# A change to a kernel

A Trainium2 kernel in raw Bass. Each change is traced through the code before it is run; then its result is given, and at the end why.

## The inputs

From the reference program:

~~~python
kernel_name = 'mk_gnn_preln_d4_gnn_r8_a684e5'
~~~

The reference program's inputs, by name, type and shape:

~~~text
x: float32 [12500, 32]
src: int32 [400000]
dst: int32 [400000]
edge_attr_16: float32 [400000, 16]
edge_weight: float32 [400000]
L0_gnn_W1f: float32 [80, 64]
L0_gnn_b1f: float32 [64]
L0_gnn_W2f: float32 [64, 32]
L0_gnn_b2f: float32 [32]
L0_gnn_W1b: float32 [80, 64]
L0_gnn_b1b: float32 [64]
L0_gnn_W2b: float32 [64, 32]
L0_gnn_b2b: float32 [32]
L0_gnn_W1n: float32 [64, 64]
L0_gnn_b1n: float32 [64]
L0_gnn_W2n: float32 [64, 32]
L0_gnn_b2n: float32 [32]
L2_gnn_eps: float32 [1]
L3_gnn_W1: float32 [32, 64]
L3_gnn_b1: float32 [64]
L3_gnn_W2: float32 [64, 32]
L3_gnn_b2: float32 [32]
~~~

## The kernel

This version passes the check below. Parts that the changes do not touch are left out, as marked.

~~~python
from contextlib import ExitStack
import numpy as np
import concourse.bass as bass
from concourse import mybir
F32 = mybir.dt.float32
BF16 = mybir.dt.bfloat16
FP8 = mybir.dt.float8e4
I32 = mybir.dt.int32
ALU = mybir.AluOpType
ACT = mybir.ActivationFunctionType
AX = mybir.AxisListType.X
P = 128
# ... lines 13 to 32 left out
def build(nc, a, out, n_nodes, n_edges):
# ... lines 34 to 40 left out
    SPANS = max(NC // SPAN_CHUNKS, 1)
    BLOCKS = -(-n_nodes // P)
    assert BLOCKS % 2 == 0 and BLOCKS * CHUNK <= BANK
# ... lines 44 to 47 left out
    RECORDS = BLOCKS * STRIDE
    assert CAPACITY <= 256 or n_nodes < 12500
    PIECES = max(d for d in range(1, 8) if BLOCKS % d == 0)
    PIECE = BLOCKS // PIECES
# ... lines 52 to 70 left out
    counts = [dram(f"counts{lo}", [hi - lo, P, BLOCKS, SPAN // 4]) for lo, hi in HALVES]
    local_table = dram("local_table", [BLOCKS, P, DEEP * SPANS * 2])
    row_edges = dram("row_edges", [P, 1])
    worst_rank = dram("worst_rank", [P, CHUNK])
    feats = [dram(f"feats{n}", [BLOCKS * P, D]) for n in range(4)]
# ... lines 76 to 81 left out
    with ctx:
        def sb(name, shape, dt=F32, c=ctx):
            return c.enter_context(nc.sbuf_tensor(name, shape, dt))
        def sem(name, c=ctx):
            return c.enter_context(nc.semaphore(name))
# ... lines 87 to 97 left out
        before = sb("before", [P, P])
# ... lines 99 to 124 left out
        emptied = sem("emptied")
        with ExitStack() as c:
# ... lines 127 to 130 left out
            z_ready, filled, made, v = (sem(n) for n in ("z_ready", "filled", "made", "const_v"))
            IOTAS = 3 + (SPANS > 1)
            with nc.Block() as block:
# ... lines 134 to 170 left out
                def _(sp):
# ... lines 172 to 175 left out
                    tails = [(pre_dst[n_nodes:n_nodes + P], P)] + [(t[n_nodes:BLOCKS * P], D) for t in feats] * (BLOCKS * P > n_nodes)
# ... lines 177 to 179 left out
                    sp.dma_start(records[0:RECORDS].rearrange("(p b r) c -> p b (r c)", p=P, b=BLOCKS),
                                 empty.ap().bitcast(F32).to_broadcast([P, BLOCKS, STRIDE // P * WORDS])).then_inc(emptied, DMA)
        with ExitStack() as c:
# ... lines 183 to 198 left out
            loaded, v, stored, back, spanned, based = (
                sem(n) for n in ("idx_loaded", "idx_v", "idx_stored", "idx_back", "idx_spanned", "idx_based"))
            HEAD = (SPANS - 1) * SPAN_CHUNKS
            with nc.Block() as block:
# ... lines 203 to 230 left out
                def _(dve):
# ... lines 232 to 236 left out
                    step(nc.vector.tensor_reduce(chunk_low[:, :], by_chunk, AX, ALU.min))
                    step(nc.vector.tensor_reduce(chunk_high[:, :], by_chunk, AX, ALU.max))
                    step(nc.vector.tensor_copy(src_f[:, :, :], src_i[:, :, :]))
                    step(nc.vector.tensor_copy(src_t[:, :, :], src_f[:, :, :].rearrange("g p t -> g t p")))
                    step(nc.vector.tensor_reduce(low[:, :], chunk_low[:, :], AX, ALU.min))
                    step(nc.vector.tensor_reduce(high[:, :], chunk_high[:, :], AX, ALU.max))
# ... lines 243 to 247 left out
                    for row, out_, op in ((low_row, span_low, ALU.min), (high_row, span_high, ALU.max)):
                        if HEAD:
                            step(nc.vector.tensor_reduce(out_[:, 0:SPANS - 1], row[:, 0:HEAD].rearrange("o (s c) -> o s c", s=SPANS - 1), AX, op))
                        step(nc.vector.tensor_reduce(out_[:, SPANS - 1:SPANS], row[:, HEAD:NC], AX, op))
# ... lines 252 to 258 left out
                    step(nc.vector.tensor_reduce(widest_span[:, :], span_high[:, :], AX, ALU.max))
# ... lines 260 to 271 left out
                    step(nc.vector.tensor_reduce(widest[:, :], extent[:, :], AX, ALU.max))
# ... lines 273 to 277 left out
        def layernorm(step, act_done, dve_ready, n, t):
            mean, var, xc, sq = t
            step(nc.vector.tensor_reduce(mean[:, :], x[:, :, :], AX, ALU.add))
# ... lines 281 to 283 left out
            step(nc.vector.tensor_reduce(var[:, :], sq[:, :, :], AX, ALU.add))
# ... lines 285 to 299 left out
        with ExitStack() as c:
# ... lines 301 to 308 left out
            w_in, v, ready, rooted, s_cols, s_tr, s_feat, s_mm, s_out, s_st = (sem(n) for n in names)
            with nc.Block() as block:
                @block.sync
                def _(sp):
# ... lines 313 to 315 left out
                    with sp.Fori(0, TURNS) as i:
                        sp.wait_ge(s_out, i * 2 + 2)
                        for n, table in enumerate((pre_src, pre_dst)):
                            sp.dma_start(table[0:n_nodes].rearrange("(p j) f -> p j f", p=LANES)[:, bass.ds(i * QUAD, QUAD)],
# ... lines 320 to 322 left out
                def _(dve):
                    step = Chain(dve, v)
                    layernorm(step, rooted, ready, 1, t)
                    with dve.Fori(0, TURNS) as i:
                        nc.vector.tensor_copy(cols[:, :, :], h[:, bass.ds(i * QUAD, QUAD), :]).then_inc(s_cols, 1)
# ... lines 328 to 352 left out
        def node_mlp(tag, given, k, w1, b1, w2, fn, taken):
            with ExitStack() as c:
# ... lines 355 to 364 left out
                w_in, s_cols, s_tr, s_feat, s_hid, s_act, s_mm, s_out, s_turn = (sem(f"{tag}_{n}") for n in names)
                with nc.Block() as block:
# ... lines 367 to 372 left out
                    def _(dve):
                        with dve.Fori(0, TURNS) as i:
                            nc.vector.tensor_copy(cols[:, :, :], given[:, bass.ds(i * QUAD, QUAD), :]).then_inc(s_cols, 1)
# ... lines 376 to 378 left out
                            nc.vector.tensor_copy(taken[:, bass.ds(i * QUAD, QUAD), :],
# ... lines 380 to 403 left out
        def window_rows(sp, table, base):
            return table[bass.ds(base, WINDOW)]
        def fetch_base(eng, g):
            at = base_row[0:1, g:g + 1] if isinstance(g, int) else base_row[0:1, bass.ds(g, 1)]
            return eng.value_load(at, min_val=0, max_val=n_nodes - 1)
        def at_group(table, g):
            return table[g] if isinstance(g, int) else table[bass.ds(g, 1)].rearrange("o p t -> (o p) t")
        def row_group(table, g, first=0, count=TILES):
            flat = table.rearrange("g t p -> g (t p)")
            one = flat[g:g + 1] if isinstance(g, int) else flat[bass.ds(g, 1)]
# ... lines 414 to 420 left out
        def merge_steps(dve, s, count, cols, row, same, earlier, twin, away, to_row, rest=6):
# ... lines 422 to 427 left out
            add(nc.vector.tensor_reduce(twin[:, :], earlier[:, :, :], AX, ALU.add), 3)
# ... lines 429 to 431 left out
        def general_sum(c, tag, table, total, width, weights):
# ... lines 433 to 443 left out
            p_merged = c.enter_context(nc.psum_tensor(f"{tag}_g_p", [P, BANK], F32))
            g_got, g_added = sem(f"{tag}_g_got"), sem(f"{tag}_g_added")
            g_in, g_step, g_merged, g_copied, g_free, g_turn = stage = [
                sem(f"{tag}_g_{n}", c) for n in ("in", "step", "merged", "copied", "free", "turn")]
            loads = 4 if weights is not None else 3
            steps = 8 if weights is not None else 7
            def sync(sp):
                with sp.Fori(0, NG) as g:
                    for m in range(CHUNKS):
                        part = slice(m * CHUNK, (m + 1) * CHUNK)
                        sp.wait_ge(g_free, g * CHUNKS + (m + 1))
                        sp.dma_start(src_i[:, :], at_group(a["src"], g)[:, part]).then_inc(g_in, DMA)
                        sp.dma_start(cols[:, :], at_group(dst_cols, g)[:, part]).then_inc(g_in, DMA)
                        sp.dma_start(flat(same_row[:, :, :]), row_group(dst_rows, g, m * CHUNK, CHUNK)).then_inc(g_in, DMA)
                        if weights is not None:
                            sp.dma_start(wgt[:, :], at_group(weights, g)[:, part]).then_inc(g_in, DMA)
            def gpsimd(pool):
                pool.sem_inc(g_free, 1)
                with pool.Fori(0, NG) as g:
                    for m in range(CHUNKS):
                        n = g * CHUNKS + m
                        pool.wait_ge(g_in, n * (loads * DMA) + loads * DMA)
                        pool.sem_inc(g_turn, 1)
                        for t in range(CHUNK):
                            nc.gpsimd.indirect_dma_start(
                                out=got[:, t, 0:D], out_offset=None, in_=table,
                                in_offset=bass.IndirectOffsetOnAxis(ap=src_i[:, t:t + 1], axis=0)).then_inc(g_got, DMA)
                        pool.wait_ge(g_copied, n + 1)
                        pool.sem_inc(g_turn, 1)
                        for t in range(CHUNK):
                            nc.gpsimd.indirect_dma_start(
                                out=total, out_offset=bass.IndirectOffsetOnAxis(ap=to_row[:, t:t + 1], axis=0),
                                in_=merged[:, t, :], in_offset=None, compute_op=ALU.add).then_inc(g_added, DMA)
                            pool.wait_ge(g_added, n * (CHUNK * DMA) + (t + 1) * DMA)
                            pool.sem_inc(g_turn, 1)
                        pool.sem_inc(g_free, 1)
            def vector(dve):
                with dve.Fori(0, NG) as g:
                    for m in range(CHUNKS):
                        n = g * CHUNKS + m
                        dve.wait_ge(g_in, n * (loads * DMA) + loads * DMA)
                        nc.vector.memset(got[:, :, D:D + 1], 1.0).then_inc(g_step, 1)
                        merge_steps(dve, g_step, n * steps + 1, cols[:, :], same_row, same, earlier, twin, away, to_row)
                        if weights is not None:
                            dve.wait_ge(g_got, n * (CHUNK * DMA) + CHUNK * DMA)
                            nc.vector.tensor_tensor(got[:, :, 0:D], got[:, :, 0:D],
                                                    wgt[:, :].unsqueeze(2).to_broadcast([P, CHUNK, D]), ALU.mult).then_inc(g_step, 1)
                        dve.wait_ge(g_merged, n + 1)
                        nc.vector.tensor_copy(merged[:, :, :], p_merged[:, 0:CHUNK * width].rearrange(
                            "p (t w) -> p t w", t=CHUNK)).then_inc(g_copied, 1)
            def tensor(pe):
                with pe.Fori(0, NC) as n:
                    pe.wait_ge(g_got, n * (CHUNK * DMA) + CHUNK * DMA)
                    pe.wait_ge(g_step, n * steps + steps)
                    for t in range(CHUNK):
                        last = nc.tensor.matmul(p_merged[:, t * width:(t + 1) * width], same[:, t, :],
                                                got[:, t, 0:width], start=True, stop=True)
                    last.then_inc(g_merged, 1)
            def scalar(act):
                act.sem_inc(g_turn, 1)
            return sync, gpsimd, vector, tensor, scalar, stage
        def weighted_sum(tag, table, total, weights):
            with ExitStack() as c:
                LOADS = 3
                src_i = [sb(f"{tag}_src{k}", [P, TILES], I32, c=c) for k in range(2)]
                local = [sb(f"{tag}_local{k}", [P, TILES], c=c) for k in range(2)]
                wgt = [sb(f"{tag}_wgt{k}", [P, TILES], c=c) for k in range(2)]
                got = [sb(f"{tag}_got{k}", [P, TILES, D], c=c) for k in range(2)]
                hot = [sb(f"{tag}_hot{k}", [P, TILES, WINDOW], c=c) for k in range(2)]
                old = [sb(f"{tag}_old{k}", [WINDOW, D], c=c) for k in range(2)]
                new = [sb(f"{tag}_new{k}", [WINDOW, D], c=c) for k in range(2)]
                p_sum = [c.enter_context(nc.psum_tensor(f"{tag}_p{k}", [WINDOW, BANK], F32)) for k in range(2)]
                s_got = [sem(f"{tag}_got{k}") for k in range(2)]
                s_in, s_hot, s_summed, s_used, s_old = ([sem(f"{tag}_{n}{k}", c) for k in range(2)]
                                                       for n in ("in", "hot", "summed", "used", "old"))
                s_stored, s_turn = sem(f"{tag}_stored", c), sem(f"{tag}_turn", c)
                BIN = DEEP * SPANS
                RING = 5 if SPANS % 5 == 0 else 2
                place = [sb(f"{tag}_place{k}", [P, DEEP, SPANS, 2], c=c) for k in range(2)]
                place_b = [sb(f"{tag}_place_b{k}", [P, DEEP, SPANS, 2], BF16, c=c) for k in range(2)]
# ... lines 524 to 532 stand in the diff
                g_sync, g_gpsimd, g_vector, g_tensor, g_scalar, g_stage = general_sum(c, tag, table, total, D, weights)
                half = BLOCKS // 2
                assert half <= PAIRS or n_nodes < 12500
                KEPT = len(HALVES) * DMA
                BOTH = min(half, PAIRS)
                with nc.Block() as block:
                    @block.sync
                    def _(sp):
                        def load(k, g, i):
                            sp.wait_ge(s_summed[k], i + 1)
                            sp.dma_start(src_i[k][:, :], at_group(a["src"], g)).then_inc(s_in[k], DMA)
                            sp.dma_start(local[k][:, :], at_group(local_cols, g)).then_inc(s_in[k], DMA)
                            sp.dma_start(wgt[k][:, :], at_group(weights, g)).then_inc(s_in[k], DMA)
                        def add_window(k, g, i):
                            base = fetch_base(sp, g)
                            rows = window_rows(sp, total, base)
                            sp.dma_start(old[k][:, :], rows).then_inc(s_old[k], DMA)
                            sp.wait_ge(s_used[k], i + 2)
                            sp.dma_start(rows, new[k][:, :]).then_inc(s_stored, DMA)
                            sp.wait_ge(s_stored, (g + 1) * DMA)
                            sp.sem_inc(s_turn, 1)
                        def load_block(k, b, turn):
                            sp.wait_ge(s_to, (turn + 1) * SPANS)
                            table = local_table[b] if isinstance(b, int) else local_table[bass.ds(b % BLOCKS, 1)].rearrange("o p n -> (o p) n")
                            sp.dma_start(place[k][:, :, :, :].rearrange("p d s w -> p (d s w)"), table).then_inc(s_place[k], DMA)
                        def fast():
                            load(0, 0, 0)
                            load_block(0, 0, 0)
                            with sp.Fori(0, BOTH) as i:
                                for k in range(2):
                                    load(1 - k, i * 2 + (k + 1), i + k)
                                    load_block(1 - k, i * 2 + (k + 1), i * 2 + (k + 1))
                                    add_window(k, i * 2 + k, i)
                            if BOTH < half:
                                with sp.Fori(BOTH, half) as i:
                                    for k in range(2):
                                        load_block(1 - k, i * 2 + (k + 1), i * 2 + (k + 1))
                            if BOTH < PAIRS:
                                with sp.Fori(BOTH, PAIRS) as i:
                                    for k in range(2):
                                        load(1 - k, i * 2 + (k + 1), i + k)
                                        add_window(k, i * 2 + k, i)
                            add_window(0, NG - 1, PAIRS)
                            sp.wait_ge(s_place[0], (half + 1) * DMA)
                            sp.wait_ge(s_most, 1)
                            sp.dma_start(row_edges, most[:, :]).then_inc(s_row_most, DMA)
                            sp.wait_ge(s_row_most, DMA)
                            sp.dma_start(row_most[:, :], row_edges.rearrange("p o -> o p")).then_inc(s_row_most, DMA)
                        both_paths(sp, all_fit, fast, lambda: g_sync(sp))
                    @block.gpsimd
                    def _(pool):
                        def gather(k, i):
                            pool.wait_ge(s_in[k], i * (LOADS * DMA) + LOADS * DMA)
                            pool.sem_inc(s_turn, 1)
                            for t in range(TILES):
                                nc.gpsimd.indirect_dma_start(
                                    out=got[k][:, t, :], out_offset=None, in_=table,
                                    in_offset=bass.IndirectOffsetOnAxis(ap=src_i[k][:, t:t + 1], axis=0)).then_inc(s_got[k], DMA)
                        def fast():
                            with pool.Fori(0, PAIRS) as i:
                                gather(0, i)
                                gather(1, i)
                            gather(0, PAIRS)
                        both_paths(pool, all_fit, fast, lambda: g_gpsimd(pool))
                    @block.vector
                    def _(dve):
                        def one_hot(k, i):
                            dve.wait_ge(s_in[k], i * (LOADS * DMA) + LOADS * DMA)
                            nc.vector.tensor_tensor(
                                hot[k][:, :, :], column[:, 0:WINDOW].unsqueeze(1).to_broadcast([P, TILES, WINDOW]),
                                local[k][:, :].unsqueeze(2).to_broadcast([P, TILES, WINDOW]), ALU.is_equal).then_inc(s_hot[k], 1)
                        def weigh(k, i):
                            dve.wait_ge(s_got[k], i * (TILES * DMA) + TILES * DMA)
                            nc.vector.tensor_tensor(got[k][:, :, :], got[k][:, :, :],
                                                    wgt[k][:, :].unsqueeze(2).to_broadcast([P, TILES, D]), ALU.mult).then_inc(s_hot[k], 1)
                        def add_old(k, i):
# ... lines 609 to 618 stand in the diff
                                place_b[k][:, :, :, 0:1].rearrange("p d s o -> p (d s) o").to_broadcast([P, BIN, P]), ALU.is_equal).then_inc(s_from, 1)
                            for s in range(SPANS):
                                dve.wait_ge(s_count, b * SPANS + (s + 1))
                                for d in range(DEEP):
                                    last = nc.vector.tensor_scalar(to_hot[(k * SPANS + s) % RING][:, d, :], column_b[:, :],
                                                                   place[k][:, d, s, 1:2], None, ALU.is_equal)
# ... lines 625 to 630 stand in the diff
                            with dve.Fori(0, BOTH) as i:
                                for k in range(2):
                                    weigh(k, i)
                                    one_hot(1 - k, i + k)
                                    one_hot_block(k, i * 2 + k, i)
                                    add_old(k, i)
                            if BOTH < half:
                                with dve.Fori(BOTH, half) as i:
                                    for k in range(2):
                                        one_hot_block(k, i * 2 + k, i)
                            if BOTH < PAIRS:
                                with dve.Fori(BOTH, PAIRS) as i:
                                    for k in range(2):
                                        weigh(k, i)
                                        one_hot(1 - k, i + k)
# ... lines 646 to 654 stand in the diff
                            step(nc.vector.tensor_copy(dense[:, :], held[:, :]))
                        def general():
                            nc.vector.tensor_copy(dense[:, :], all_fit[:, :])
                            g_vector(dve)
                        both_paths(dve, all_fit, fast, general)
                    @block.scalar
                    def _(act):
                        def copy_block(k, b, turn):
                            act.wait_ge(s_kept[k], turn * KEPT + KEPT)
                            for s in range(SPANS):
# ... lines 665 to 676 stand in the diff
                                for k in range(2):
                                    copy_block(k, i * 2 + k, i)
                            for k in range(2):
                                act.wait_ge(s_kept[k], (half + 1) * KEPT)
                        both_paths(act, all_fit, fast, lambda: g_scalar(act))
                    @block.tensor
                    def _(pe):
                        def sum_group(k, i):
                            pe.wait_ge(s_got[k], i * (TILES * DMA) + TILES * DMA)
                            pe.wait_ge(s_hot[k], i * 2 + 2)
                            pe.wait_ge(s_used[k], i + 1)
                            for t in range(TILES):
                                last = nc.tensor.matmul(p_sum[k][:, 0:D], hot[k][:, t, :], got[k][:, t, :],
                                                        start=t == 0, stop=t == TILES - 1)
                            last.then_inc(s_summed[k], 1)
                        def count_block(k, b):
                            pe.wait_ge(s_from, b * 2 + 2)
# ... lines 694 to 700 stand in the diff
                                last.then_inc(s_count, 1)
                        def fast():
                            pe.sem_inc(s_count, RING)
                            for k in range(2):
                                pe.sem_inc(s_summed[k], 1)
                            with pe.Fori(0, BOTH) as i:
                                for k in range(2):
                                    sum_group(k, i)
                                    count_block(k, i * 2 + k)
                            if BOTH < half:
                                with pe.Fori(BOTH, half) as i:
                                    for k in range(2):
                                        count_block(k, i * 2 + k)
                            if BOTH < PAIRS:
                                with pe.Fori(BOTH, PAIRS) as i:
                                    for k in range(2):
                                        sum_group(k, i)
# ... lines 718 to 724 stand in the diff
                parts = sb(f"{tag}_parts", [P, BLOCKS, SPLIT], BF16, c=c)
                piece = [sb(f"{tag}_piece{q}", [P, PIECE, SPAN], FP8, c=c) for q in range(PIECES)]
                wide = sb(f"{tag}_wide", [SPLIT, SPAN], c=c)
                QUARTERS = SPAN // P
                old = sb(f"{tag}_old", [P, QUARTERS, width], c=c)
                new = sb(f"{tag}_new", [P, QUARTERS, width], c=c)
                p_wide = c.enter_context(nc.psum_tensor(f"{tag}_p_wide", [SPLIT, SPAN], F32))
                p_node = c.enter_context(nc.psum_tensor(f"{tag}_p_node", [P, BANK], F32))
                s_piece = [sem(f"{tag}_piece{q}", c) for q in range(PIECES)]
                s_feat, s_parts, s_used, s_copied, s_node, s_old, s_new, s_stored, s_turn = stage = [
                    sem(f"{tag}_{n}", c) for n in ("feat", "parts", "used", "copied", "node", "old", "new", "stored", "turn")]
                g_sync, g_gpsimd, g_vector, g_tensor, g_scalar, g_stage = general_sum(c, tag, table[0:n_nodes], total, width, None)
                with nc.Block() as block:
                    @block.sync
                    def _(sp):
                        def fast():
                            sp.dma_start(feat[:, :, :], table.rearrange("(b p) f -> p b f", p=P)).then_inc(s_feat, DMA)
                            for span_table, (lo, hi) in zip(counts, HALVES):
                                with sp.Fori(lo, hi) as s:
                                    for q in range(PIECES):
                                        sp.wait_ge(s_used, s * PIECES + (q + 1))
                                        sp.dma_start(piece[q].ap().bitcast(F32), span_table[bass.ds(s - lo, 1), :, q * PIECE:(q + 1) * PIECE, :].rearrange(
                                            "o p b n -> (o p) b n")).then_inc(s_piece[q], DMA)
                        both_paths(sp, dense, fast, lambda: g_sync(sp))
                    @block.gpsimd
                    def _(pool):
                        both_paths(pool, dense, lambda: pool.sem_inc(s_turn, 1), lambda: g_gpsimd(pool))
                    @block.vector
                    def _(dve):
                        def fast():
                            step = Chain(dve, s_parts)
                            dve.wait_ge(s_feat, DMA)
                            for n in range(PARTS):
                                part = parts[:, :, n * D:(n + 1) * D]
                                step(nc.vector.tensor_copy(part, feat[:, :, :]))
                                if n < PARTS - 1:
                                    step(nc.vector.tensor_tensor(feat[:, :, :], feat[:, :, :], part, ALU.subtract))
                            step(nc.vector.memset(parts[:, :, PARTS * D:SPLIT], 1.0))
                            with dve.Fori(0, SPANS) as s:
                                dve.wait_ge(s_node, s + 1)
                                dve.wait_ge(s_old, s * DMA + DMA)
                                nc.vector.tensor_tensor(new[:, :, :], p_node[:, 0:QUARTERS * width].rearrange("p (q w) -> p q w", q=QUARTERS),
                                                        old[:, :, :], ALU.add).then_inc(s_new, 1)
                        both_paths(dve, dense, fast, lambda: g_vector(dve))
                    @block.scalar
                    def _(act):
                        def fast():
                            with act.Fori(0, SPANS) as s:
                                base = act.value_load(span_row[0:1, bass.ds(s, 1)], min_val=0, max_val=n_nodes - 1)
                                rows = total[bass.ds(base, SPAN)].rearrange("(q p) w -> p q w", p=P)
                                act.dma_start(old[:, :, :], rows).then_inc(s_old, DMA)
                                act.wait_ge(s_used, s * PIECES + 2 * PIECES)
                                nc.scalar.activation(wide[:, :], p_wide[:, :], ACT.Copy).then_inc(s_copied, 1)
                                act.wait_ge(s_new, s + 1)
                                act.dma_start(rows, new[:, :, :]).then_inc(s_stored, DMA)
                                act.wait_ge(s_stored, s * DMA + DMA)
                                act.sem_inc(s_turn, 1)
                        both_paths(act, dense, fast, lambda: g_scalar(act))
                    @block.tensor
                    def _(pe):
                        def fast():
                            pe.sem_inc(s_used, PIECES)
                            pe.wait_ge(s_parts, 2 * PARTS)
                            with pe.Fori(0, SPANS) as s:
                                for q in range(PIECES):
                                    pe.wait_ge(s_piece[q], s * DMA + DMA)
                                    pe.sem_inc(s_turn, 1)
                                    for b in range(PIECE):
                                        last = nc.tensor.matmul(p_wide[:, :], parts[:, q * PIECE + b, :], piece[q][:, b, :],
                                                                start=q == 0 and b == 0, stop=q == PIECES - 1 and b == PIECE - 1)
                                    last.then_inc(s_used, 1)
                                pe.wait_ge(s_copied, s + 1)
                                for q in range(QUARTERS):
                                    last = nc.tensor.matmul(p_node[:, q * width:(q + 1) * width], wide[:, q * P:(q + 1) * P],
                                                            gather_parts[:, 0:width], start=True, stop=True)
                                last.then_inc(s_node, 1)
                        both_paths(pe, dense, fast, lambda: g_tensor(pe))
                cleared([*s_piece, *stage, *g_stage])
        BANKS = [(0, 3), (3, CHUNK)]
        def flat(ap):
# ... lines 805 to 824 left out
        with ExitStack() as c:
# ... lines 826 to 836 left out
            own = [sb(f"e_own{k}", [P, CHUNK, BLOCKS], BF16, c=c) for k in range(2)]
            ranked = sb("e_ranked", [P, CHUNK, BLOCKS], c=c)
# ... lines 839 to 841 left out
            carry = sb("e_carry", [1, BLOCKS], BF16, c=c)
# ... lines 843 to 857 left out
            s_in, s_got, s_used, s_old = ([sem(f"e_{n}{k}", ctx if n == "got" else c) for k in range(2)]
                                           for n in ("in", "got", "used", "old"))
            s_recs = [sem(f"e_recs{q}") for q in range(2)]
            (s_w, s_const, s_hot_t, s_step, s_hidden, s_relu, s_flow, s_flowed, s_summed, s_ranked, s_carried, s_sent,
             s_stored, s_turn, s_worst, s_split) = (sem(f"e_{n}", c) for n in (
# ... lines 863 to 868 left out
            s_fits, s_turn_v, s_worst_in = (sem(f"e_{n}", c) for n in ("fits", "worst_step", "worst_in"))
            WEIGHTS = 4 + 2 * (2 + CHUNK)
            with nc.Block() as block:
                @block.sync
                def _(sp):
# ... lines 874 to 883 left out
                    def attributes(g):
                        return a["edge_attr_16"][g] if isinstance(g, int) else a["edge_attr_16"][bass.ds(g, 1)].rearrange("o f n -> (o f) n")
# ... lines 886 to 919 left out
                def _(pool):
                    def gather(k, t):
                        nc.gpsimd.indirect_dma_start(
                            out=got[k][:, t, :], out_offset=None, in_=pre_src,
                            in_offset=bass.IndirectOffsetOnAxis(ap=src_i[k][:, t:t + 1], axis=0)).then_inc(s_got[k], DMA)
                    def group(k, i, following):
# ... lines 926 to 928 left out
                        for m in range(CHUNKS):
# ... lines 930 to 939 left out
                            for t in range(CHUNK):
                                nc.gpsimd.indirect_dma_start(
                                    out=records, out_offset=bass.IndirectOffsetOnAxis(ap=to_row[j % SLOTS][:, t:t + 1], axis=0),
# ... lines 943 to 960 left out
                def _(dve):
# ... lines 962 to 973 left out
                    def chunk(k, m, i):
# ... lines 975 to 984 left out
                        nc.vector.tensor_tensor(own[q][:, :, :], column[:, 0:BLOCKS].unsqueeze(1).to_broadcast([P, CHUNK, BLOCKS]),
                                                bins[k][:, part].unsqueeze(2).to_broadcast([P, CHUNK, BLOCKS]), ALU.is_equal).then_inc(s_step, 1)
# ... lines 987 to 996 left out
                        shape = [P, CHUNK, BLOCKS]
                        add(nc.vector.tensor_tensor(ranked[:, :, :], p_rank[:, 0:CHUNK * BLOCKS].rearrange("p (t b) -> p t b", t=CHUNK),
                                                    own[q][:, :, :], ALU.mult))
                        add(nc.vector.tensor_reduce(rank[:, :], ranked[:, :, :], AX, ALU.add))
                        add(nc.vector.scalar_tensor_tensor(out=slot[:, :], in0=rank[:, :], scalar=float(SPANS), in1=starts[k][:, part],
                                                           op0=ALU.mult, op1=ALU.add))
                        at = span_no[:, n:n + 1] if isinstance(n, int) else span_no[:, bass.ds(n, 1)]
# ... lines 1004 to 1031 left out
                    step(nc.vector.tensor_reduce(top[:, :], worst_row[:, :], AX, ALU.max))
# ... lines 1033 to 1037 left out
                def _(act):
                    act.wait_ge(s_w, WEIGHTS * DMA)
                    def chunk(k, m, i):
# ... lines 1041 to 1043 left out
                        at = keep[0:1, n:n + 1] if isinstance(n, int) else keep[0:1, bass.ds(n, 1)]
                        nc.scalar.activation(carry[:, :], p_carry[:, 0:BLOCKS], ACT.Copy, scale=at).then_inc(s_carried, 1)
# ... lines 1046 to 1067 left out
                def _(pe):
                    pe.wait_ge(s_w, WEIGHTS * DMA)
                    pe.wait_ge(s_const, 2)
                    def chunk(k, m, i):
# ... lines 1072 to 1076 left out
                        counted = p_rank[:, 0:CHUNK * BLOCKS].rearrange("p (t b) -> p t b", t=CHUNK)
                        nc.tensor.matmul(counted, ones[0:1, :], carry[0:1, :].unsqueeze(1).to_broadcast([1, CHUNK, BLOCKS]), start=True, stop=False)
                        for t in range(CHUNK):
                            nc.tensor.matmul(counted[:, t, :], behind[:, :], own[q][:, t, :], start=False, stop=False)
                        for t in range(CHUNK - 1):
                            nc.tensor.matmul(counted[:, t + 1:CHUNK, :], ones[:, :],
                                             own[q][:, t:t + 1, :].to_broadcast([P, CHUNK - 1 - t, BLOCKS]), start=False, stop=t == CHUNK - 2)
                        nc.tensor.matmul(p_carry[:, 0:BLOCKS], ones[0:1, 0:1], carry[0:1, :], start=True, stop=False)
                        for t in range(CHUNK):
                            last = nc.tensor.matmul(p_carry[:, 0:BLOCKS], ones[:, 0:1], own[q][:, t, :], start=False, stop=t == CHUNK - 1)
# ... lines 1087 to 1114 left out
        with ExitStack() as c:
# ... lines 1116 to 1140 left out
            s_in = [sem(f"s_in{k}", c) for k in range(2)]
            g_got, g_added = ([sem(f"g_{n}{d}") for d in range(2)] for n in ("got", "added"))
            s_hot, s_total, s_taken, s_local, s_wide, s_copied = (
                sem(f"s_{n}", c) for n in ("hot", "total", "taken", "local", "wide", "copied"))
            s_stored = [sem(f"s_stored{k}", c) for k in range(2)]
            g_w, g_step, g_relu, g_flow, g_flowed, g_copied, g_free, g_turn = (
                sem(f"g_{n}", c) for n in ("weights", "step", "relu", "flow", "flowed", "copied", "free", "turn"))
            g_in, g_zeroed, g_merged, g_hidden = s_in[0], s_hot, s_total, s_taken
            g_loads = 7
            half = BLOCKS // 2
            WEIGHTS = 2 + 2 * (2 + CHUNK)
            with nc.Block() as block:
                @block.sync
                def _(sp):
                    def block_records(b):
                        return records[bass.ds(b * STRIDE, STRIDE)].rearrange("(d p s) c -> p d (s c)", d=DEEP, p=P)
                    def fast():
# ... lines 1158 to 1161 left out
                        with sp.Fori(0, half) as i:
                            for k in range(2):
                                sp.wait_ge(s_local, i * 2 + (k + 1))
                                sp.wait_ge(s_wide, i * 2 + (k + 1))
                                following = (i * 2 + (k + 2)) % BLOCKS
                                sp.dma_start(slot(k), block_records(following)).then_inc(s_in[k], DMA)
                                sp.wait_ge(s_taken, i * 2 + (k + 1))
                                sp.dma_start(bwd_sum[bass.ds((i * 2 + k) * P, P)], total[k][:, :]).then_inc(s_stored[k], DMA)
                                sp.dma_start(local_table[bass.ds(i * 2 + k, 1)].rearrange("o p n -> (o p) n"),
                                             local[k][:, :, :, :].rearrange("p d s w -> p (d s w)")).then_inc(s_stored[k], DMA)
                        for k in range(2):
                            sp.wait_ge(s_stored[k], (BLOCKS + 2) * DMA)
                        for k in range(2):
                            sp.wait_ge(s_in[k], (half + 1) * DMA)
                    def general():
# ... lines 1177 to 1184 left out
                        with sp.Fori(0, NG) as g:
                            features = a["edge_attr_16"][bass.ds(g, 1)].rearrange("o f n -> (o f) n")
# ... lines 1187 to 1196 left out
                def _(pool):
                    def fast():
                        pool.sem_inc(g_turn, 1)
                    def general():
                        pool.sem_inc(g_free, 1)
                        with pool.Fori(0, NG) as g:
                            for m in range(CHUNKS):
# ... lines 1204 to 1206 left out
                                for t in range(CHUNK):
                                    for d, table in enumerate((pre_src, pre_dst[0:n_nodes])):
                                        nc.gpsimd.indirect_dma_start(
                                            out=got[d][:, t, :], out_offset=None, in_=table,
                                            in_offset=bass.IndirectOffsetOnAxis(ap=g_ints[d][:, t:t + 1], axis=0)).then_inc(g_got[d], DMA)
                                pool.wait_ge(g_copied, n * 2 + 2)
                                pool.sem_inc(g_turn, 1)
                                for t in range(CHUNK):
                                    for d, table in enumerate((bwd_sum, fwd_general)):
                                        nc.gpsimd.indirect_dma_start(
                                            out=table, out_offset=bass.IndirectOffsetOnAxis(ap=to_row[d][:, t:t + 1], axis=0),
# ... lines 1218 to 1249 left out
                def _(act):
                    def fast():
                        for k in range(2):
                            act.sem_inc(s_stored[k], 2 * DMA)
                        with act.Fori(0, half) as i:
                            for k in range(2):
# ... lines 1256 to 1259 left out
                                nc.scalar.activation(wide[:, :], p_wide[k][:, 0:P], ACT.Copy).then_inc(s_copied, 1)
# ... lines 1261 to 1275 left out
                def _(pe):
                    def fast():
                        with pe.Fori(0, half) as i:
                            for k in range(2):
# ... lines 1280 to 1286 left out
                                pe.wait_ge(s_copied, i * 2 + (k + 1))
# ... lines 1288 to 1307 left out
            cleared([*s_in, s_hot, s_total, s_taken, *s_stored, s_local, s_wide, s_copied, g_w, g_step, g_relu, g_flow, g_flowed, g_copied, g_free, g_turn])
        with ExitStack() as c:
# ... lines 1310 to 1312 left out
            p_in, v = sem("part_in"), sem("part_v")
# ... lines 1314 to 1330 left out
            v, ready, rooted, stored = (sem(n) for n in ("n1_v", "n1_ready", "n1_root", "n1_stored"))
# ... lines 1332 to 1350 left out
        def node_step(tag, constants, kept, ops, roots, total, width=D):
            with ExitStack() as c:
# ... lines 1353 to 1355 left out
                s_in, v, ready, rooted, stored = (sem(f"{tag}_{n}") for n in ("sums_in", "v", "ready", "root", "stored"))
# ... lines 1357 to 1399 left out
        with ExitStack() as keep:
# ... lines 1401 to 1413 left out
            v, stored = sem("n5_v"), sem("n5_stored")
# ... lines 1415 to 1451 left out
~~~

## The check

Each version is built for the chip and then run in the instruction-level simulator with its race detector on. The run must end, and the outputs must be finite and agree with the reference within bounds. A version can fail by a data race, a semaphore race, a deadlock, NaN or inf, wrong values, a read of memory that it has not written, or a refusal by the build. The simulator fills memory that was never written with NaN and refuses most reads of bytes that still belong to an earlier tile.

## Change 1, to the kernel above

~~~diff
--- before.py
+++ after.py
@@ -524,9 +524,10 @@
                 from_hot = [sb(f"{tag}_from_hot{k}", [P, DEEP, SPANS, P], BF16, c=c) for k in range(2)]
                 to_hot = [sb(f"{tag}_to_hot{r}", [P, DEEP, SPAN], BF16, c=c) for r in range(RING)]
                 counted = [sb(f"{tag}_counted{k}", [P, SPANS, SPAN], FP8, c=c) for k in range(2)]
-                edges = sb(f"{tag}_edges", [P, BLOCKS, SPANS], c=c)
+                edges = [sb(f"{tag}_edges{k}", [P, SPANS], c=c) for k in range(2)]
+                most_edges = sb(f"{tag}_most_edges", [P, SPANS], c=c)
                 most, row_most, held = sb(f"{tag}_most", [P, 1], c=c), sb(f"{tag}_row_most", [1, P], c=c), sb(f"{tag}_held", [1, 1], c=c)
-                s_most, s_row_most = sem(f"{tag}_most", c), sem(f"{tag}_row_most", c)
+                s_most, s_row_most, s_noted = (sem(f"{tag}_{n}", c) for n in ("s_most", "s_row_most", "noted"))
                 p_count = [c.enter_context(nc.psum_tensor(f"{tag}_p_count{r}", [P, BANK], F32)) for r in range(RING)]
                 s_place, s_kept = ([sem(f"{tag}_{n}{k}", c) for k in range(2)] for n in ("place", "kept"))
                 s_from, s_to, s_count, s_copied = (sem(f"{tag}_{n}", c) for n in ("from", "to", "count", "copied"))
@@ -609,10 +610,14 @@
                             dve.wait_ge(s_summed[k], i + 2)
                             dve.wait_ge(s_old[k], i * DMA + DMA)
                             nc.vector.tensor_tensor(new[k][:, :], p_sum[k][:, 0:D], old[k][:, :], ALU.add).then_inc(s_used[k], 1)
+                        def note_edges(k, b):
+                            dve.wait_ge(s_copied, b * SPANS + (SPANS + RING))
+                            nc.vector.tensor_tensor(most_edges[:, :], most_edges[:, :], edges[k][:, :], ALU.max).then_inc(s_noted, 1)
                         def one_hot_block(k, b, turn):
                             dve.wait_ge(s_place[k], turn * DMA + DMA)
                             dve.wait_ge(s_count, b * SPANS + RING)
                             nc.vector.tensor_copy(place_b[k][:, :, :, :], place[k][:, :, :, :]).then_inc(s_from, 1)
+                            note_edges(k, b)
                             dve.wait_ge(s_from, b * 2 + 1)
                             nc.vector.tensor_tensor(
                                 from_hot[k][:, :, :, :].rearrange("p d s e -> p (d s) e"), column_s[:, :].unsqueeze(1).to_broadcast([P, BIN, P]),
@@ -625,6 +630,9 @@
                                 last.then_inc(s_to, 1)
                         def fast():
                             dve.sem_inc(s_to, 2 * SPANS)
+                            nc.vector.memset(most_edges[:, :], 0.0)
+                            for k in range(2):
+                                nc.vector.memset(edges[k][:, :], 0.0)
                             for k in range(2):
                                 dve.sem_inc(s_used[k], 1)
                             one_hot(0, 0)
@@ -646,9 +654,11 @@
                                         add_old(k, i)
                             weigh(0, PAIRS)
                             add_old(0, PAIRS)
-                            dve.wait_ge(s_copied, BLOCKS * SPANS + RING)
+                            for k in range(2):
+                                note_edges(k, BLOCKS + k)
+                            dve.wait_ge(s_noted, BLOCKS + 2)
                             step = Chain(dve, s_most)
-                            step(nc.vector.tensor_reduce(most[:, :], edges[:, :, :].rearrange("p b s -> p (b s)"), AX, ALU.max))
+                            step(nc.vector.tensor_reduce(most[:, :], most_edges[:, :], AX, ALU.max))
                             dve.wait_ge(s_row_most, 2 * DMA)
                             step(nc.vector.tensor_reduce(held[:, :], row_most[:, :], AX, ALU.max))
                             step(nc.vector.tensor_scalar(held[:, :], held[:, :], float(MOST), None, ALU.is_le))
@@ -665,12 +675,12 @@
                                 act.wait_ge(s_count, b * SPANS + (s + 1 + RING))
                                 act.sem_inc(s_turn, 1)
                                 nc.scalar.activation(counted[k][:, s, :], p_count[(k * SPANS + s) % RING][:, :], ACT.Copy,
-                                                     accum_out=edges[:, bass.ds(b, 1), s], saturate=True).then_inc(s_copied, 1)
-                            act.wait_ge(s_copied, b * SPANS + (SPANS + RING))
+                                                     accum_out=edges[k][:, s:s + 1], saturate=True).then_inc(s_copied, 1)
+                            act.wait_ge(s_copied, b * SPANS + (3 * SPANS + RING))
                             for table, (lo, hi) in zip(counts, HALVES):
                                 act.dma_start(table[:, :, bass.ds(b, 1), :].rearrange("s p o n -> p (s o) n"), counted[k].ap().bitcast(F32)[:, lo:hi, :]).then_inc(s_kept[k], DMA)
                         def fast():
-                            act.sem_inc(s_copied, RING)
+                            act.sem_inc(s_copied, 2 * SPANS + RING)
                             for k in range(2):
                                 act.sem_inc(s_kept[k], KEPT)
                             with act.Fori(0, half) as i:
@@ -694,7 +704,7 @@
                             for s in range(SPANS):
                                 r = (k * SPANS + s) % RING
                                 pe.wait_ge(s_to, b * SPANS + (s + 1 + 2 * SPANS))
-                                pe.wait_ge(s_copied, b * SPANS + (s + 1))
+                                pe.wait_ge(s_copied, b * SPANS + (s + 1 + 2 * SPANS))
                                 for d in range(DEEP):
                                     last = nc.tensor.matmul(p_count[r][:, :], from_hot[k][:, d, s, :], to_hot[r][:, d, :],
                                                             start=d == 0, stop=d == DEEP - 1)
@@ -718,7 +728,7 @@
                             sum_group(0, PAIRS)
                         both_paths(pe, all_fit, fast, lambda: g_tensor(pe))
                 cleared([*s_in, *s_hot, *s_summed, *s_used, *s_old, s_stored, s_turn, *s_place, *s_kept, s_from, s_to,
-                         s_count, s_copied, s_most, s_row_most, *g_stage])
+                         s_count, s_copied, s_most, s_row_most, s_noted, *g_stage])
         def counted_sum(tag, table, total, width):
             with ExitStack() as c:
                 feat = sb(f"{tag}_feat", [P, BLOCKS, D], c=c)
~~~

### Trace

1. The hunks in order.
- Hunk 1: `edges` [P, BLOCKS, SPANS] becomes two tensors `edges[k]` [P, SPANS] plus `most_edges` [P, SPANS]. The two semaphore names gain an `s_` prefix, and `s_noted` is new.
- Hunk 2: `note_edges(k, b)` is added. It waits on `s_copied`, takes a max into `most_edges` and increments `s_noted`. It is called between the `place_b` copy and the `s_from` wait.
- Hunk 3: three memsets in `fast`, none with an increment.
- Hunk 4: two trailing notes, a wait for `s_noted` at BLOCKS + 2, and a reduce over `most_edges`.
- Hunk 5: ACT's `accum_out` becomes `edges[k][:, s:s + 1]`. The base of `s_copied` rises by 2*SPANS.
- Hunk 6: PE's threshold rises by 2*SPANS.
- Hunk 7: `s_noted` joins `cleared`.

2. Names and space. `edges[k]` and `most_edges` are written by the memsets under those names. The large `edges` goes away, so SBUF shrinks by about (BLOCKS - 3)*SPANS*4 bytes per partition. The tags `_edges0`, `_edges1`, `_most_edges`, `_s_most`, `_s_row_most` and `_noted` collide with nothing printed. One semaphore is added; the total cannot be formed from the printed lines.

3. Operands. The max takes two fp32 SBUF inputs of [P, SPANS] starting at partition 0, into SBUF, which is legal on VectorE. `accum_out` is [P, 1] fp32 in SBUF. The final reduce runs over [P, SPANS] into [P, 1]. All are legal.

4. Does the shift of `s_copied` stay consistent? Old start: RING. New start: 2*SPANS + RING.
- PE for copy number n = b*SPANS + s waits n + 1 + 2*SPANS, so n + 1 - RING real copies, as before. At n = 0 this holds at once.
- ACT after block b waits b*SPANS + 3*SPANS + RING, so (b + 1)*SPANS real copies: its own block, as before.
The shift is exact. All increments come from ACT, so no other engine's increment can meet these waits.

5. What does `note_edges(k, b)` wait for? `b * SPANS + (SPANS + RING)` minus the base gives (b - 1)*SPANS real copies, so blocks 0 to b - 2.
- b = 0: threshold SPANS + RING against a base of 2*SPANS + RING; it passes and reads the memset zeros.
- b = 1: the threshold equals the base; it passes.
- b = 2: SPANS copies, block 0, whose sums lie in `edges[0]`. Right.
- b = BLOCKS: blocks through BLOCKS - 2, in `edges[0]` since BLOCKS is even.
- b = BLOCKS + 1: BLOCKS*SPANS copies, so block BLOCKS - 1 in `edges[1]`.
Every block is noted once, and the maximum has the same value as before.

6. Can ACT overwrite `edges[k]` before the note reads it? ACT for block b waits for `s_count` of block b. PE there waits `pe.wait_ge(s_from, b * 2 + 2)`, which is raised by the from_hot instruction issued after `note_edges(k, b)` on VectorE. The Trainium skill's TensorE page calls the VectorE queue strict FIFO, and the printed code already lets one increment on `last` stand for DEEP earlier instructions. The WAR chain is therefore DVE to PE to ACT. The initial memset before ACT's write rides on the same chain.

7. Deadlock? At block b the DVE has already waited `s_count >= b*SPANS + RING`, so PE has finished block b - 1. ACT's copies of block b - 2 need only those counts and `s_kept`, which comes from its own DMAs. Nothing there needs the DVE to advance past the note. The last thresholds are reached exactly. `s_noted` reaches BLOCKS + 2: BLOCKS from the loops and two at the end. There is no hang.

8. `most_edges` is read and written by every note on one engine. Is each read ordered after the previous write? The Trainium skill's VectorE page says the drain does not make a same-engine read-after-write safe, and that a semaphore or an intervening op removed the stale reads measured. The printed code treats such reads as needing a wait: `place_b` is copied with an increment on `s_from`, then `dve.wait_ge(s_from, b * 2 + 1)` precedes its reader.

9. Inside the loop, note(b - 1) then note(b). Block b waits `s_count` at b*SPANS + RING, which needs PE's count of block b - 1. That needs `s_from` >= 2b, from a from_hot that follows note(b - 1). The indirect chain covers these pairs.

10. The first trip. `nc.vector.memset(most_edges[:, :], 0.0)` carries no increment. Up to note(0, 0) the DVE waits on `s_in[0]`, `s_got[0]`, `s_in[1]`, `s_place[0]` at DMA, `s_count` at RING and `s_copied` at SPANS + RING.
- `s_place[0]` rests on `s_to`, raised by `dve.sem_inc(s_to, 2 * SPANS)` before the memset.
- `s_count` at RING comes from `pe.sem_inc`, and the `s_copied` base comes from `act.sem_inc`.
- The gathers rest on `s_summed` from `pe.sem_inc` and on loads.
None of these follows completion of a memset. The reads of `most_edges` and `edges[0]` in note(0, 0) have no semaphore path from their writes. Several vector ops stand between, so hardware would likely read zeros, but a detector requiring completion edges sees an unordered RAW.

11. The tail is tighter. `for k in range(2): note_edges(k, BLOCKS + k)` issues two maxima with only `dve.wait_ge(s_copied, ...)` between them. That wait is met by ACT's copies of block BLOCKS - 1, which depend on from_hot(BLOCKS - 1), older than note(0, BLOCKS). So the second max reads the SPANS columns the first has just written, with no vector op between and no `s_noted` wait. This is the case the VectorE page measures as stale. The wait at BLOCKS + 2 comes only after both.

12. Other readers of the result. `dve.wait_ge(s_noted, BLOCKS + 2)` orders the reduce after both notes. The `s_most` and `s_row_most` counts are unchanged. The clear of `s_noted` follows a completed wait on it; the general path leaves it at 0.

13. Weighing. Counts, capacity of `edges[k]`, values and progress all hold. What remains is the same-engine read-after-write on `most_edges` and `edges[0]`, from the uncounted memsets to note(0, 0), met first and on every schedule, and again on `most_edges` between the two trailing notes. The surrounding code guards this kind of dependence with explicit waits, so the race detector is expected to report a data race. The remaining doubt is whether it treats in-order VectorE instructions as ordered.

Verdict before the run: it fails with a data race (chance of passing: 20 in 100).

### Result

The version failed with a data race.

~~~text
RaceCondition: Single-core race (core 0)
READ(l1_most_edges) without proper synchronization with prior op WRITE(l1_most_edges) which is DVE instruction #9842, but this READ is only synchronized with DVE instructions through #9841.
Prior Instruction I-6007 : DVE Memset out=[dt.float32@l1_most_edges_set:[[25, 128], [1, 25]]] mode=Const constant=0 
Current Instruction I-6047 : DVE TensorTensor wait:S[l1_copied]>=R[DVE_tmp_6044] out=[dt.float32@l1_most_edges_set:[[25, 128], [1, 25]]] in=[dt.float32@l1_most_edges_set:[[25, 128], [1, 25]], dt.float32@l1_edges0_set:[[25, 128], [1, 25]]] op=AluOpType.max  update:S[l1_noted]++1
~~~

## Trying a fix

Step 10 found it: I-6007, DVE #9842, is the uncounted memset of `l1_most_edges`; I-6047 is the max of note(0, 0), whose own wait is only on `l1_copied` and which is synchronized through #9841. Step 11's trailing pair has the same slip.

~~~diff
--- before.py
+++ after.py
@@ -613,4 +613,5 @@
                         def note_edges(k, b):
                             dve.wait_ge(s_copied, b * SPANS + (SPANS + RING))
+                            dve.wait_ge(s_noted, b + 3)
                             nc.vector.tensor_tensor(most_edges[:, :], most_edges[:, :], edges[k][:, :], ALU.max).then_inc(s_noted, 1)
                         def one_hot_block(k, b, turn):
@@ -631,7 +632,7 @@
                         def fast():
                             dve.sem_inc(s_to, 2 * SPANS)
-                            nc.vector.memset(most_edges[:, :], 0.0)
+                            nc.vector.memset(most_edges[:, :], 0.0).then_inc(s_noted, 1)
                             for k in range(2):
-                                nc.vector.memset(edges[k][:, :], 0.0)
+                                nc.vector.memset(edges[k][:, :], 0.0).then_inc(s_noted, 1)
                             for k in range(2):
                                 dve.sem_inc(s_used[k], 1)
@@ -657,5 +658,5 @@
                             for k in range(2):
                                 note_edges(k, BLOCKS + k)
-                            dve.wait_ge(s_noted, BLOCKS + 2)
+                            dve.wait_ge(s_noted, BLOCKS + 5)
                             step = Chain(dve, s_most)
                             step(nc.vector.tensor_reduce(most[:, :], most_edges[:, :], AX, ALU.max))
~~~

Three memsets and b earlier notes give exactly b + 3 before note b, so each max follows every earlier write of `most_edges`, the trailing pair included; the last wait becomes BLOCKS + 5. VectorE alone raises `s_noted`, and each wait counts only older instructions, so neither deadlock nor semaphore race should follow. No tensor or semaphore is added. The remaining risk is a second fault hidden behind the first, in `edges[k]` or the shifted `s_copied`. Chance of passing: 87 in 100.

The patched version passed the check.

The run confirms that the patched version is free of the reported race and that the new counts block nothing; the patched version was not run on a chip. The patch cures the fault and keeps the whole change. Inside the loop, from the second note on, the added wait orders nothing new, since step 9's chain already held there; it matters at the first note and at the second trailing one. No run tested those two places apart.

## Why change 1 failed

What decides is that VectorE queue order alone does not order a write before a later read of the same bytes. The message shows this for the detector. Before the change these lines needed no such wait: VectorE only read `edges`, each column was written by ScalarE, and the reduce waited for `s_copied` at `BLOCKS * SPANS + RING`. The running maximum made VectorE its own producer.

On a chip the reported pair is likely harmless: six vector ops stand between, and the page measured that one intervening op removes the stale read. The two trailing notes are adjacent with no completion wait between them, which resembles the measured stale case. A stale read there could drop the maximum noted for block BLOCKS - 2 (not run). The passing version does not have that fault.

The trace in hindsight. The forecast was right, and step 10 decided it. Recounted, the `s_copied` shift of 2*SPANS, the (b - 1)*SPANS copies behind each note, and the final `s_noted` of BLOCKS + 2 all hold for the failing version. Step 11 overstates in saying "This is the case the VectorE page measures as stale": the page measured a per-partition scalar operand and a copy of a tile's tail, not an in-place max, so the trailing pair only resembles them. The result settles step 13's doubt: the detector does not take in-order VectorE instructions as ordered. Step 11's second pair is not shown by the message; the patched version's wait covers it. Step 12's remark on the clear rests on `cleared`, whose body is left out. Step 6 miscounts by one: the increment on `last` stands for DEEP instructions, of which DEEP - 1 are earlier ones; its chain does not depend on that. The patched version's pass is consistent with the write-after-read chain of step 6, without settling it for the chip.

To carry over. When a per-block buffer is replaced by a running maximum updated in place on VectorE, check that every read of the accumulator has an explicit drain between it and the last write, or waits on a semaphore raised by that write, or by something that follows that write's completion, including the initial memset and back-to-back updates after the loop.
